# A change to a kernel

A Trainium2 kernel in Tile. Each change is traced through the code before it is run; then its result is given, and at the end why.

## The inputs

The reference program's inputs, by name, type and shape:

~~~text
x: float32 [8, 96, 64, 64]
L0_conv_ln1_w: float32 [96]
L0_conv_ln1_b: float32 [96]
L0_conv_in_proj_w: float32 [384, 96]
L0_conv_conv_w: float32 [192, 1, 3, 3]
L0_conv_conv_b: float32 [192]
L0_conv_x_proj_w: float32 [4, 38, 192]
L0_conv_dt_projs_w: float32 [4, 192, 6]
L0_conv_dt_projs_b: float32 [4, 192]
L0_conv_A_logs: float32 [4, 192, 16]
L0_conv_Ds: float32 [4, 192]
L0_conv_out_norm_w: float32 [192]
L0_conv_out_norm_b: float32 [192]
L0_conv_out_proj_w: float32 [96, 192]
L0_conv_skip_scale: float32 [96]
L0_conv_skip_scale2: float32 [96]
L0_conv_ln2_w: float32 [96]
L0_conv_ln2_b: float32 [96]
L0_conv_cab1_w: float32 [32, 96, 3, 3]
L0_conv_cab1_b: float32 [32]
L0_conv_cab2_w: float32 [96, 32, 3, 3]
L0_conv_cab2_b: float32 [96]
L0_conv_ca1_w: float32 [3, 96]
L0_conv_ca1_b: float32 [3]
L0_conv_ca2_w: float32 [96, 3]
L0_conv_ca2_b: float32 [96]
L1_attn_Wqkv: float32 [96, 288]
L1_attn_bqkv: float32 [288]
L1_attn_Wff: float32 [96, 96]
L1_attn_bff: float32 [96]
L1_ffn_W1: float32 [384, 96]
L1_ffn_b1: float32 [384]
L1_ffn_W2: float32 [96, 384]
L1_ffn_b2: float32 [96]
~~~

## The kernel

This version passes the check below. Parts that the changes do not touch are left out, as marked.

~~~python
from contextlib import ExitStack
from itertools import chain
import concourse.bass as bass
import concourse.tile as tile
from concourse import mybir
from concourse.masks import make_identity
from concourse._compat import with_exitstack
F32 = mybir.dt.float32
F16 = mybir.dt.float16
F8 = mybir.dt.float8e5
AF = mybir.ActivationFunctionType
ALU = mybir.AluOpType
AX = mybir.AxisListType
PSUM = bass.MemoryType.PSUM
DRAM = bass.MemoryType.DRAM
ENG = mybir.EngineType
B, C, HW = 8, 96, 64
L = HW * HW
DI, N, R = 192, 16, 6
T = 512
NC = L // T
G = 4
XD = 2 * (R + 2 * N)
HID = 384
W2 = HW + 2
WORK = 14
HB = 6
RATE = 1.125
LAG = (None, None)
@with_exitstack
def kernel_body(ctx: ExitStack, tc: tile.TileContext, a, out):
    nc = tc.nc
    P = 128
    ctx.enter_context(tc.manual_schedule(engines={ENG.PE, ENG.Activation, ENG.DVE, ENG.Pool, ENG.SP}))
    wp = ctx.enter_context(tc.tile_pool(name="weights", bufs=1))
    dram = ctx.enter_context(tc.tile_pool(name="scratch", bufs=2, space=DRAM))
    psum = ctx.enter_context(tc.tile_pool(name="psum", bufs=1, space=PSUM))
    BANKS = {"da": 3, "dt": 1, "f": 2, "y01": 1, "y2": 1}
    def bank(tag, name):
        return psum.tile([P, T], F32, tag=tag, name=name, bufs=BANKS[tag])
    ident = wp.tile([P, P], F32, name="ident")
    make_identity(nc, ident)
    def const(shape, value, name):
        t = wp.tile(shape, F32, name=name)
        nc.vector.memset(t, value)
        return t
# ... lines 47 to 49 left out
    def centering(n, m, diagonal, name):
        t = wp.tile([n, n if diagonal else P], F32, name=name)
        if diagonal:
            nc.vector.tensor_scalar(t, ident[:n, :n], 1.0 / m, None, ALU.subtract)
        else:
            nc.vector.memset(t, -1.0 / m)
        return t
# ... lines 57 to 60 left out
    halves = wp.tile([P, 64], F32, name="halves")
# ... lines 62 to 64 left out
    for base, mult, step in ((0, 1, -16), (15, -1, 16)):
        nc.gpsimd.affine_select(
            out=heads, in_=heads, compare_op=ALU.is_ge, fill=0.0, base=base,
            pattern=[[step, 6], [0, 16]], channel_multiplier=mult,
        )
    def into(t, src):
        nc.sync.dma_start(t, src)
        return t
    def load(name, shape):
        return into(wp.tile(shape, F32, name="w_" + name), a[name])
    xp_a = wp.tile([P, 2, XD], F32, name="xp_a")
    xp_b = wp.tile([P, 2, XD], F32, name="xp_b")
    cb_a = wp.tile([P, 1], F32, name="cb_a")
    cb_b = wp.tile([P, 1], F32, name="cb_b")
# ... lines 79 to 84 left out
    dt_w = wp.tile([P, 3, P], F32, name="dt_w")
# ... lines 86 to 91 left out
    wb = (load("wout01", [P, C]), wp.tile([P, C], F32, name="wout2"))
    wy = (wp.tile([P, C], F32, name="wy_a"), wp.tile([64, C], F32, name="wy_b"))
    skip2 = load("skip_scale2", [C, 1])
    cab1_b = wp.tile([P, 1], F32, name="cab1_b")
    for q in range(4):
        into(cab1_b[32 * q : 32 * q + 32], a["cab1_b"])
    cab2_w = wp.tile([C, 3, C], F32, name="cab2_w")
# ... lines 99 to 107 left out
    taps = wp.tile([C + 1, 9, DI], F32, name="taps")
    wz = wp.tile([C + 1, DI], F32, name="wz")
    cab1_w = wp.tile([C + 1, 9, 32], F32, name="cab1_w")
    dskip = wp.tile([C, C], F32, name="dskip")
    dd_a, dd_b = wp.tile([P, P], F32, name="dd_a"), wp.tile([64, 64], F32, name="dd_b")
    q8 = {}
    with tc.tile_pool(name="raw", bufs=1) as rp:
        def raw(name, shape):
            return into(rp.tile(shape, F32, name="raw_" + name), a[name])
        def quantized(name, shape, pool):
            q8[name] = pool.tile(shape, F8, name="q8_" + name)
            nc.vector.tensor_copy(q8[name], raw(name, shape), saturate=False)
            return q8[name]
        def widened(name, shape):
            t = wp.tile(shape, F32, name=name)
            nc.vector.tensor_copy(t, quantized(name, shape, rp))
            return t
# ... lines 125 to 127 left out
        def affine(w, b, srcs):
            m = rp.tile([C, C + 1], F32, name=w + "_m")
            nc.vector.tensor_scalar(m[:, 0:C], ident[:C, :C], raw(w, [C, 1]), None, ALU.mult)
            nc.vector.tensor_copy(m[:, C : C + 1], raw(b, [C, 1]))
            for dst, src in srcs:
                ps = bank("f", "fold")[: C + 1, : src.shape[1]]
                nc.tensor.matmul(ps, m, src, start=True, stop=True)
                nc.vector.tensor_copy(dst, ps)
        win_x = raw("win_x", [C, 3, P])
        wx0 = rp.tile([C, DI], F32, name="wx0")
        nc.vector.tensor_copy(wx0.rearrange("c (j d) -> c j d", j=3), win_x[:, :, 0:64])
        wx = rp.tile([C + 1, DI], F32, name="wx")
# ... lines 140 to 142 left out
        cwd = dram.tile([9, DI], F32, name="cwd", bufs=1)
        for j in range(3):
            into(cwd[:, 64 * j : 64 * j + 64], a["conv_w"][0:64, j, :].rearrange("p k -> k p"))
        cw = into(rp.tile([C + 1, 9, DI], F32, name="cw"), cwd.unsqueeze(0).to_broadcast([C + 1, 9, DI]))
        nc.vector.tensor_tensor(taps, cw, wx.unsqueeze(1).to_broadcast([C + 1, 9, DI]), ALU.mult)
        nc.vector.tensor_scalar(dskip, ident[:C, :C], raw("skip_scale", [C, 1]), None, ALU.mult)
        for name, dst, n in (("ds01", dd_a, P), ("ds2", dd_b, 64)):
            total = rp.tile([n, 1], F32, name="sum_" + name)
# ... lines 151 to 156 left out
        on_b2 = rp.tile([P, 1], F32, name="on_b2")
        for h in range(2):
            into(on_b2[64 * h : 64 * h + 64], a["on_b2"])
        nc.vector.tensor_scalar(wb[0], wb[0], raw("on_b01", [P, 1]), None, ALU.mult)
        nc.vector.tensor_scalar(wb[1], wb[1], on_b2, None, ALU.mult)
    pad = [wp.tile([C + 1, 8, W2], F32, name=f"pad{i}") for i in range(2)]
    for t in pad:
        nc.gpsimd.memset(t, 0.0)
        nc.gpsimd.memset(t[C : C + 1, :, 1 : HW + 1], 1.0)
    gm = wp.tile([P, 8, W2], F32, name="gm")
    nc.gpsimd.memset(gm, 0.0)
    dts = [wp.tile([P, T], F32, name=f"dts{i}") for i in range(2)]
    for t in dts:
        nc.vector.memset(t, 1.0)
    xnd = dram.tile([C + 1, W2, W2], F32, name="xnd", bufs=1)
    xld = dram.tile([C + 1, W2, W2], F32, name="xld", bufs=1)
    mid = dram.tile([32, W2, W2], F32, name="mid", bufs=1)
# ... lines 174 to 176 left out
    gram = wp.tile([C + 1, C + 1], F32, name="gram")
    totals = wp.tile([C, NC], F32, name="totals")
    sp = ctx.enter_context(tc.tile_pool(name="scan", bufs=2))
    fp = ctx.enter_context(tc.tile_pool(name="side", bufs=1))
    def work(name, p=P):
        return fp.tile([P, T], F32, tag="w", name=name, bufs=WORK)[:p]
    def windowed(ap):
        return ap.rearrange("p (w i j) -> p i w j", w=8, i=8)
    def raster(ap):
        return ap.rearrange("p (i w j) -> p i w j", i=8, w=8)
    def square(ap):
        return ap.rearrange("p (r w) -> p r w", r=8)
    def columns(ap, c):
        return ap.rearrange("p (h w i j) -> p w h j i", h=8, w=8, i=8)[:, c]
    def scanned(ap):
        return ap.rearrange("p (h j i) -> p h j i", h=8, j=8)
    def transposed(ap):
        return ap.rearrange("p (w i j) -> p w j i", w=8, i=8)
    def to_columns(t, c):
        return t.rearrange("d (w h e) -> d h w e", w=8, h=8)[:, c]
    def by_window(ap):
        return ap.rearrange("p (w e) -> p w e", w=8)
    def inner(im, r0):
        return im[:, r0 + 1 : r0 + 9, 1 : HW + 1]
    def rows2(img, r):
        return into(fp.tile([C + 1, 18, W2], F32, tag="im", name="im", bufs=2), img[:, r : r + 18, :])
    def inv_std(v, sign=1.0):
        r = work("rstd", C)
        nc.scalar.activation(r, v, AF.Ln, bias=eps[:C, :], scale=sign)
        nc.scalar.activation(r, r, AF.Exp, scale=-0.5)
        return r
    def norm(src):
        d = bank("f", "ctr")[:C, :]
        nc.tensor.matmul(d, cen_c, src, start=True, stop=True)
        yield from LAG
        sq = work("sq", C)
        nc.scalar.activation(sq, d, AF.Square)
        yield
        v = bank("f", "var")[:C, :]
        nc.tensor.matmul(v, ones_c, sq, start=True, stop=True)
        yield from LAG
        r = inv_std(v)
        yield from LAG
        return d, r
    def table(name):
        nc.scalar.preload_act_table_set(name)
    def front(b, s):
        s["zd"] = dram.tile([DI, L], F32, tag="zd", name="zd")
        s["base"] = dram.tile([C, L], F32, tag="base", name="base")
        s["u"] = [dram.tile([DI, L], F32, tag=f"u{p}", name=f"u{p}") for p in range(2)]
        s["y"] = [dram.tile([DI, L], F32, tag=f"y{p}", name=f"y{p}") for p in range(2)]
        s["xd"] = [dram.tile([XD, L], F32, tag=f"xd{p}", name=f"xd{p}") for p in range(2)]
        def xload(c):
            return into(work("x", C), a["x"][b, :, bass.ts(c, T)])
        x = xload(0)
        yield from LAG
        for c in range(NC):
            ahead = xload(c + 1) if c + 1 < NC else None
            d, r = yield from norm(x)
            xn = pad[c % 2]
            nc.vector.tensor_tensor(xn[0:C, :, 1 : HW + 1], square(d), square(r), ALU.mult)
            yield
            nc.sync.dma_start(xnd[:, 1 + 8 * c : 9 + 8 * c, :], xn)
            x = ahead
        yield
        def conv(jobs, lo, n):
            for k0 in range(0, 9, 3):
                for k in range(k0, k0 + 3):
                    dy, dx = divmod(k, 3)
                    for ps, im, r0 in jobs:
                        nc.tensor.matmul(
                            ps, taps[:, k, lo : lo + n], im[:, r0 + dy : r0 + dy + 8, dx : dx + HW],
                            start=k == 0, stop=k == 8,
                        )
                yield
        def silu(pre):
            table("silu_and_others")
            nc.scalar.activation(pre, pre, AF.Silu)
            table("natural_log_exp_and_others")
        def spill(dst, cs, pre):
            for q in range(2):
                nc.sync.dma_start(dst[0:P, cs[q]], pre[:, q, :])
                nc.sync.dma_start(dst[P:DI, cs[q]], pre[64 * q : 64 * q + 64, 2, :])
        for c0 in range(0, NC, 2):
            cs = (bass.ts(c0, T), bass.ts(c0 + 1, T))
            half = (slice(0, 64), slice(64, P))
            im = rows2(xnd, 8 * c0)
            x = [xload(c0), xload(c0 + 1)]
            pre = fp.tile([P, 3, T], F32, tag="pre", name="prez")
            yield from LAG
            for q in range(2):
                ps = bank("f", "z")
                nc.tensor.matmul(ps, wz[:, 0:P], inner(im, 8 * q), start=True, stop=True)
                yield from LAG
                nc.scalar.copy(pre[:, q, :], ps)
            ps = bank("f", "z")
            for q in range(2):
                nc.tensor.matmul(ps[half[q], :], wz[:, P:DI], inner(im, 8 * q), start=True, stop=True)
            yield from LAG
            nc.scalar.copy(pre[:, 2, :], ps)
            silu(pre)
            yield from LAG
            spill(s["zd"], cs, pre)
            for q in range(2):
                ps = bank("f", "base")[:C, :]
                nc.tensor.matmul(ps, dskip, x[q], start=True, stop=False)
                nc.tensor.matmul(ps, wb[0], pre[:, q, :], start=False, stop=False)
                nc.tensor.matmul(ps, wb[1][half[q], :], pre[half[q], 2, :], start=False, stop=True)
                yield from LAG
                ev = work("ev", C)
                nc.scalar.copy(ev, ps)
                yield
                nc.sync.dma_start(s["base"][:, cs[q]], ev)
            pre = fp.tile([P, 3, T], F32, tag="pre", name="preu")
            for q in range(2):
                ps = bank("f", "conv")
                yield from conv([(ps, im, 8 * q)], 0, P)
                yield
                nc.scalar.activation(windowed(pre[:, q, :]), raster(ps), AF.Identity, bias=cb_a)
            ps = bank("f", "conv")
            yield from conv([(ps[half[q], :], im, 8 * q) for q in range(2)], P, 64)
# ... lines 298 to 302 left out
            for i in range(3):
                col = work("col")
                nc.scalar.copy(scanned(col), transposed(pre[:, i, :]))
                yield from LAG
                for q, d in ((i, slice(0, P)),) if i < 2 else ((0, slice(P, DI)), (1, slice(P, DI))):
                    src = col if i < 2 else col[half[q]]
                    nc.sync.dma_start(to_columns(s["u"][1][d], c0 + q), by_window(src))
            for q in range(2):
                for p in range(2):
                    ps = bank("f", "xdbl")[:XD, :]
                    nc.tensor.matmul(ps, xp_a[:, p, :], pre[:, q, :], start=True, stop=False)
                    nc.tensor.matmul(ps, xp_b[half[q], p, :], pre[half[q], 2, :], start=False, stop=True)
                    yield from LAG
                    ev = work("ev", XD)
                    if p:
                        nc.scalar.copy(scanned(ev), transposed(ps))
                        yield
                        nc.sync.dma_start(to_columns(s["xd"][1], c0 + q), by_window(ev))
                    else:
                        nc.scalar.copy(ev, ps)
                        yield
                        nc.sync.dma_start(s["xd"][0][:, cs[q]], ev)
        yield
    def back_end(b, s):
        x1d = dram.tile([C, L], F32, tag="x1d", name="x1d", bufs=1)
        td = dram.tile([C, L], F32, tag="td", name="td", bufs=1)
        lnd = dram.tile([C + 1, L], F32, tag="lnd", name="lnd", bufs=1)
        def fetch(c):
            cs = bass.ts(c, T)
            return (
                into(work("ya"), s["y"][0][0:P, cs]), into(work("yb", 64), s["y"][0][P:DI, cs]),
                into(work("za"), s["zd"][0:P, cs]), into(work("zb", 64), s["zd"][P:DI, cs]),
                into(work("bs", C), s["base"][:, cs]),
            )
        def gated(c, got, ahead):
            ya, yb, za, zb, base = got
            sq, yz = (work("sqa"), work("sqb", 64)), (work("yza"), work("yzb", 64))
            for i, (n, w, z) in enumerate(((P, (cen_aa, cen_x[0:64, 0:P]), za), (64, (cen_x[:, 0:64], cen_bb), zb))):
                ps = bank("f", "dy")[:n, :]
                nc.tensor.matmul(ps, w[0], ya, start=True, stop=False)
                nc.tensor.matmul(ps, w[1], yb, start=False, stop=True)
                yield from LAG
                nc.scalar.activation(raster(sq[i]), windowed(ps), AF.Square)
                nc.vector.tensor_tensor(raster(yz[i]), windowed(ps), raster(z), ALU.mult)
                yield
            v = bank("f", "var")[:C, :]
            for i, n in enumerate((P, 64)):
                nc.tensor.matmul(v, cen_x[:n, 0:C], sq[i], start=i == 0, stop=i == 1)
            yield from LAG
            r = inv_std(v, -1.0)
            yield
            ps = bank("f", "attn")[:C, :]
            for i in range(2):
                nc.tensor.matmul(ps, wy[i], yz[i], start=i == 0, stop=i == 1)
            ahead.append(fetch(c + 1) if c + 1 < NC else None)
            yield from LAG
            x1 = work("x1", C)
            nc.vector.tensor_tensor(x1, ps, r, ALU.mult)
            nc.vector.tensor_tensor(x1, x1, base, ALU.add)
            yield
            nc.sync.dma_start(x1d[:, bass.ts(c, T)], x1)
            d, r = yield from norm(x1)
            xl = pad[c % 2]
            nc.vector.tensor_tensor(xl[0:C, :, 1 : HW + 1], square(d), square(r), ALU.mult)
            yield
            nc.sync.dma_start(xld[:, 1 + 8 * c : 9 + 8 * c, :], xl)
        def first_conv(h):
            im = [rows2(xld, 32 * h + 16 * i) for i in range(2)]
            yield from LAG + LAG
            ps = bank("f", "cab1")
            for k in range(9):
                dy, dx = divmod(k, 3)
                for q in range(4):
                    nc.tensor.matmul(
                        ps[32 * q : 32 * q + 32, :], cab1_w[:, k, :],
                        im[q // 2][:, 8 * (q % 2) + dy : 8 * (q % 2) + dy + 8, dx : dx + HW],
                        start=k == 0, stop=k == 8, tile_position=(0, 32 * q),
                    )
                yield
            yield
            table("gelu_and_others")
            nc.scalar.activation(gm[:, :, 1 : HW + 1], square(ps), AF.Gelu, bias=cab1_b)
            table("natural_log_exp_and_others")
            yield from LAG
            for q in range(4):
                r = 32 * h + 8 * q + 1
                nc.sync.dma_start(mid[:, r : r + 8, :], gm[32 * q : 32 * q + 32])
            yield
        for _ in range(14):
            yield
        got = fetch(0)
        yield from LAG
        for c in range(NC):
            ahead = []
            yield from gated(c, got, ahead)
            got = ahead[0]
            if c == 4:
                yield from first_conv(0)
        yield from first_conv(1)
        def shifted(c):
            full = fp.tile([C, 8, W2], F32, tag="m3", name="m3", bufs=2)
            for dy in range(3):
                into(full[32 * dy : 32 * dy + 32], mid[:, 8 * c + dy : 8 * c + dy + 8, :])
            return full
        m3 = shifted(0)
        yield from LAG + LAG
        for c in range(NC):
            ahead = shifted(c + 1) if c + 1 < NC else None
            ps = bank("f", "cab2")[:C, :]
            for dx in range(3):
                nc.tensor.matmul(ps, cab2_w[:, dx, :], m3[:, :, dx : dx + HW], start=dx == 0, stop=dx == 2)
            yield from LAG
            t = work("t", C)
            nc.scalar.activation(t, ps, AF.Identity, bias=cab2_b)
            yield
            nc.vector.tensor_reduce(totals[:, c : c + 1], t, AX.X, ALU.add)
            nc.sync.dma_start(td[:, bass.ts(c, T)], t)
            m3 = ahead
        def tx(c):
            cs = bass.ts(c, T)
            return into(work("t", C), td[:, cs]), into(work("x1", C), x1d[:, cs])
        ahead = tx(0)
        mean = fp.tile([C, 1], F32, tag="mean", name="mean")
        nc.vector.tensor_reduce(mean, totals, AX.X, ALU.add)
        nc.vector.tensor_scalar(mean, mean, 1.0 / L, None, ALU.mult)
        ps = bank("f", "ca1")[:3, 0:1]
        nc.tensor.matmul(ps, ca1_w, mean, start=True, stop=True)
        yield from LAG
        hid = fp.tile([3, 1], F32, tag="hid", name="hid")
        nc.scalar.activation(hid, ps, AF.Relu, bias=ca1_b)
        yield
        ps = bank("f", "ca2")[:C, 0:1]
        nc.tensor.matmul(ps, ca2_w, hid, start=True, stop=True)
        yield from LAG
        gate = fp.tile([C, 1], F32, tag="gate", name="gate")
        nc.scalar.activation(gate, ps, AF.Exp, bias=ca2_b, scale=-1.0)
# ... lines 439 to 442 left out
        for c in range(NC):
            t, x1 = ahead
            ahead = tx(c + 1) if c + 1 < NC else None
            nc.scalar.activation(x1, x1, AF.Copy, scale=skip2)
            yield
            nc.vector.scalar_tensor_tensor(t, t, gate, x1, ALU.mult, ALU.add)
            yield
            nc.sync.dma_start(x1d[:, bass.ts(c, T)], t)
            d, r = yield from norm(t)
            ln = work("ln", C + 1)
            nc.gpsimd.memset(ln[C : C + 1, :], 1.0)
            nc.vector.tensor_tensor(ln[0:C, :], d, r, ALU.mult)
            yield
            nc.sync.dma_start(lnd[:, bass.ts(c, T)], ln)
            ps = bank("f", "lnt")
            for i in range(4):
                nc.tensor.transpose(
                    ps[:, i * (C + 1) : (i + 1) * (C + 1)], ln[:, bass.ts(i, P)], ident[: C + 1, : C + 1]
                )
            yield from LAG
# ... lines 463 to 470 left out
            if c == 0:
                nc.vector.tensor_copy(gram, ps)
            else:
                nc.vector.tensor_tensor(gram, ps, gram, ALU.add)
        def lt(c):
            cs = bass.ts(c, T)
            return into(work("ln", C + 1), lnd[:, cs]), into(work("t", C), x1d[:, cs])
        ahead = lt(0)
        last = gram
        for w, lhs, n, name in (
            (wkv[:, 0:C], gram, C + 1, "gk"), (None, wkv[:, C : 2 * C], C, "vk"),
            (wff, None, C, "kvf"), (None, wq, C + 1, "qkvf"),
        ):
            ps = bank("f", name)[:n, :C]
            nc.tensor.matmul(ps, last if lhs is None else lhs, last if w is None else w, start=True, stop=True)
            yield from LAG
            last = fp.tile([n, C], F32, tag=name, name=name)
# ... lines 488 to 492 left out
        for c in range(NC):
# ... lines 494 to 501 left out
            x8 = fp.tile([C, T], F8, tag="x8", name="x8")
            nc.vector.tensor_tensor(x8, d, r, ALU.mult, saturate=False)
            yield
            h16 = fp.tile([P, 3, T], F16, tag="h16", name="h16")
            h8 = fp.tile([P, 3, T], F8, tag="h8", name="h8")
            for f in range(3):
                ps = bank("f", "ff1")
                nc.tensor.matmul(ps, w1[:, bass.ts(f, P)], x8, start=True, stop=True)
                yield from LAG
                nc.scalar.copy(h16[:, f, :], ps)
                nc.scalar.activation(h16[:, f, :], h16[:, f, :], AF.Relu, bias=b1[:, f : f + 1])
            yield
            nc.scalar.activation(h8, h16, AF.Copy, saturate=False)
            yield
            ps = bank("f", "ff2")[:C, :]
            for f in range(3):
                nc.tensor.matmul(ps, w2[:, f, :], h8[:, f, :], start=f == 0, stop=f == 2)
            yield from LAG
            o16 = fp.tile([C, T], F16, tag="o16", name="o16")
            nc.scalar.copy(o16, ps)
            nc.scalar.activation(o16, o16, AF.Identity, bias=b2)
            yield
            nc.gpsimd.tensor_tensor(t, t, o16, ALU.add)
            yield from LAG
            nc.sync.dma_start(out[b, :, bass.ts(c, T)], t)
        yield
    def states(u, what, g):
        t = sp.tile([P, G, T], F32, tag="bc"[what], name="bc"[what])
        r0 = u.back * (XD // 2) + what * N + g * 2 * G
        src = u.s["xd"][u.pair][r0 : r0 + 2 * G, bass.ts(u.c, T)].rearrange("(m h) l -> h m l", h=2)
        for h in range(2):
            nc.sync.dma_start(t[64 * h : 64 * h + 64], src[h].unsqueeze(0).to_broadcast([64, G, T]))
        u.bc[what, g] = t
    def fetched(u):
        cs = bass.ts(u.c, T)
        r0 = u.back * (XD // 2) + 2 * N
        u.dts = dts[u.i % 2][32 * u.k : 32 * u.k + R + 1]
        nc.sync.dma_start(u.dts[0:R, :], u.s["xd"][u.pair][r0 : r0 + R, cs])
        u.du = sp.tile([P, 3, T], F32, tag="du", name="du")
        u.delta = sp.tile([P, 3, T], F32, tag="delta", name="delta")
        for h in range(2):
            nc.sync.dma_start(
                u.du[64 * h : 64 * h + 64], u.s["u"][u.pair][:, cs].rearrange("(j d) l -> d j l", j=3)
            )
    def steps(u, j):
        ps = bank("dt", "dt")
        nc.tensor.matmul(ps, dt_w[32 * u.k : 32 * u.k + R + 1, j, :], u.dts, start=True, stop=True)
        yield from LAG
        e = sp.tile([P, T], F32, tag="e", name="e")
        nc.scalar.activation(e, ps, AF.Abs)
        nc.scalar.activation(e, e, AF.Exp, scale=-1.0)
        yield
        nc.scalar.activation(e, e, AF.Ln, bias=one)
        yield from LAG
        nc.vector.scalar_tensor_tensor(u.delta[:, j, :], ps, 0.0, e, ALU.max, ALU.add)
        nc.gpsimd.tensor_tensor(u.du[:, j, :], u.delta[:, j, :], u.du[:, j, :], ALU.mult)
    def ahead_of(u):
        fetched(u)
        yield from LAG + LAG
        for j in range(3):
            yield from steps(u, j)
    class Unit:
        pass
    units = []
    for b in range(out.shape[0]):
        s = {"b": b}
        for pair in (1, 0):
# ... lines 569 to 575 left out
    TILES = [(g, j) for g in range(2) for j in range(3)]
    def inputs(u, n):
        g, j = TILES[n]
        hb = u.hb[n] = sp.tile([P, G, T], F32, tag="hb", name="hb", bufs=HB)
        nc.gpsimd.tensor_tensor(hb, u.bc[0, g], u.du[:, j, :].unsqueeze(1).to_broadcast([P, G, T]), ALU.mult)
    def before(u):
        src = u.s["u"][1] if u.k == 1 else u.s["y"][u.pair]
        cs = bass.ts(u.c, T)
        u.plain = [
            into(sp.tile([n, T], F32, tag=f"u{n}", name=f"u{n}", bufs=1), src[lo : lo + n, cs])
            for lo, n in ((0, P), (P, 64))
        ]
    def sums(u, ns):
        if ns[0] == 0:
            u.p = (bank("y01", "p01"), bank("y2", "p2"))
        at = (u.p[0][0:64, :], u.p[0][64:128, :], u.p[1][0:64, :])
        for m in range(G):
            for n in ns:
                g, j = TILES[n]
                nc.tensor.matmul(
                    at[j], halves, u.hb[n][:, m, :], start=g == 0 and m == 0, stop=False, skip_group_check=True
                )
        if ns[-1] == 5:
            mine = (dd_a, dd_b) if u.k == 1 else (ident, ident[0:64, 0:64])
            for ps, w, x in zip((u.p[0], u.p[1][0:64, :]), mine, u.plain):
                nc.tensor.matmul(ps, w, x, start=False, stop=True, skip_group_check=True)
    def gather(u):
        yt = []
        for ps, n in ((u.p[0], P), (u.p[1][0:64, :], 64)):
            t = work("yt", n)
            if u.k == 3:
                nc.scalar.copy(transposed(t), scanned(ps))
            else:
                nc.scalar.copy(t, ps)
            yt.append(t)
        return yt
    def put(u, yt):
        dst = u.s["y"][1 if u.k == 1 else 0]
        for t, d in zip(yt, (slice(0, P), slice(P, DI))):
            if u.k == 3:
                nc.sync.dma_start(to_columns(dst[d], u.c), by_window(t))
            else:
                nc.sync.dma_start(dst[d, bass.ts(u.c, T)], t)
    def drained(*steps):
        for g in steps:
            for _ in g:
                pass
    table("natural_log_exp_and_others")
    drained(front(0, units[0].s))
    drained(ahead_of(units[0]))
    for what in range(2):
        for g in range(2):
            states(units[0], what, g)
    inputs(units[0], 0)
    inputs(units[0], 1)
    side, coming, carry, credit = iter(()), iter(()), None, 0.0
    old = None
    kept = []
    for u in units:
        last = units[u.i - 1] if u.i else None
        after = units[u.i + 1] if u.i + 1 < len(units) else None
        if u.new:
            drained(side)
            b = u.s["b"]
            side = chain(
                back_end(b - 1, last.s) if b else (), front(b + 1, units[u.i + 32].s) if after and b + 1 < out.shape[0] else ()
            )
        if after:
            if after.new:
                drained(side)
            coming = ahead_of(after)
        if u.start:
            carry = sp.tile([P, 24], F32, tag="carry", name="carry")
        for n, (g, j) in enumerate(TILES):
            hb, at = u.hb[n], 0 if u.back else T - 1
            banked = n % 2 == 0
            for m in range(G):
# ... lines 653 to 662 left out
                if banked:
                    nc.vector.tensor_tensor(hb[:, m, :], da, u.bc[1, g][:, m, :], ALU.mult)
                    kept.append(lambda col=col, da=da, at=at: nc.scalar.copy(col, da[:, at : at + 1]))
                else:
                    kept.append(lambda: None)
                if m == 1:
                    if old:
                        old()
                        old = None
                    if n + 2 < 6:
                        inputs(u, n + 2)
                    elif after:
                        inputs(after, n - 4)
                if m == 2:
                    if n == 3:
                        sums(u, (0, 1))
                    elif n == 4:
                        sums(u, (2,))
                    elif n == 0 and last:
                        sums(last, (3, 4))
                    elif n == 1 and last:
                        sums(last, (5,))
                if m == 3:
                    if n == 1:
                        if last:
                            states(u, 1, 1)
                        if after:
                            states(after, 0, 0)
                    elif n == 2:
                        if last:
                            put(last, last.yt)
                    elif n == 3:
                        before(u)
                    elif n == 4 and after:
                        states(after, 0, 1)
                        states(after, 1, 0)
                if m == 0 and n == 2 and last:
                    last.yt = gather(last)
                next(coming, None)
                credit += RATE
                while credit >= 1:
                    credit -= 1
                    next(side, None)
            if not banked:
                def old(u=u, g=g, j=j, hb=hb, carry=carry, at=at):
                    nc.scalar.copy(
                        carry[:, 8 * j + g * G : 8 * j + g * G + G].unsqueeze(2), hb[:, :, at : at + 1]
                    )
                    nc.gpsimd.tensor_tensor(hb, hb, u.bc[1, g], ALU.mult)
        drained(coming)
    old()
    sums(u, (3, 4))
    sums(u, (5,))
    put(u, gather(u))
    drained(side)
    drained(back_end(out.shape[0] - 1, u.s))
def _layouts(i):
    import numpy as np
    def conv(name):
        return np.asarray(i["L0_conv_" + name])
    def twice(v):
        v = v.reshape(v.shape[:-1] + (3, 1, 64))
        return np.broadcast_to(v, v.shape[:-2] + (2, 64)).reshape(v.shape[:-3] + (3, 128))
    w_in = conv("in_proj_w")
    xp = conv("x_proj_w")
    xp = np.concatenate([xp[:, R:], xp[:, :R]], axis=1)
    xp = np.stack([np.concatenate([xp[p], xp[p + 2]], axis=0) for p in range(2)])
    al = conv("A_logs").reshape(4, 3, 64, 8, 2)
    ds = conv("Ds").T
    wqkv, bqkv = np.asarray(i["L1_attn_Wqkv"]), np.asarray(i["L1_attn_bqkv"])
    aug = np.concatenate([wqkv, bqkv[None]], axis=0)
    col = lambda v: np.asarray(v).reshape(-1, 1)
    return {
        "x": np.asarray(i["x"]).reshape(B, C, L),
        "ln1_w": col(conv("ln1_w")), "ln1_b": col(conv("ln1_b")),
        "win_x": twice(w_in[:DI].T), "win_z": w_in[DI:].T,
        "conv_w": twice(conv("conv_w").reshape(DI, 9).T).transpose(2, 1, 0),
        "conv_b": twice(conv("conv_b")).T,
        "x_proj": xp.reshape(2, XD, 3, 64).transpose(3, 0, 2, 1),
        "dt_w": twice(conv("dt_projs_w").transpose(2, 0, 1)),
        "dt_b": twice(conv("dt_projs_b")).transpose(2, 0, 1),
        "a_logs": al.transpose(4, 2, 0, 1, 3).reshape(128, 4, 3, 8),
        "ds01": ds[:128], "ds2": ds[128:],
        "on_w01": col(conv("out_norm_w")[:128]), "on_w2": col(conv("out_norm_w")[128:]),
        "on_b01": col(conv("out_norm_b")[:128]), "on_b2": col(conv("out_norm_b")[128:]),
        "wout01": conv("out_proj_w").T[:128], "wout2": conv("out_proj_w").T[128:],
        "skip_scale": col(conv("skip_scale")), "skip_scale2": col(conv("skip_scale2")),
        "ln2_w": col(conv("ln2_w")), "ln2_b": col(conv("ln2_b")),
        "cab1_w": conv("cab1_w").reshape(32, C, 9).transpose(1, 2, 0), "cab1_b": col(conv("cab1_b")),
        "cab2_w": conv("cab2_w").reshape(C, 32, 9).transpose(1, 2, 0), "cab2_b": col(conv("cab2_b")),
        "ca1_w": conv("ca1_w").T, "ca1_b": col(conv("ca1_b")),
        "ca2_w": conv("ca2_w").T, "ca2_b": col(conv("ca2_b")),
        "wkv": aug[:, C:], "wq": aug[:, :C].T,
        "wff": i["L1_attn_Wff"], "bff": col(i["L1_attn_bff"]),
        "w1": np.asarray(i["L1_ffn_W1"]).T,
        "w2": np.asarray(i["L1_ffn_W2"]).T.reshape(3, 128, C).transpose(1, 0, 2),
        "b1": np.asarray(i["L1_ffn_b1"]).reshape(3, 128).T, "b2": col(i["L1_ffn_b2"]),
    }
def kernel(**inputs):
# ... lines 762 to 766 left out
    for name, v in _layouts(inputs).items():
        v = np.ascontiguousarray(v)
        arrays[f"in_{name}_dram"] = v
        args[name] = nc.dram_tensor(f"in_{name}_dram", v.shape, mybir.dt.from_np(v.dtype), kind="ExternalInput").ap()
    out = nc.dram_tensor("out_0_dram", (B, C, HW * HW), F32, kind="ExternalOutput").ap()
# ... lines 772 to 776 left out
~~~

## The check

Each version is built for the chip and then run in the instruction-level simulator with its race detector on. The run must end, and the outputs must be finite and agree with the reference within bounds. A version can fail by a data race, a semaphore race, a deadlock, NaN or inf, wrong values, a read of memory that it has not written, or a refusal by the build. The simulator fills memory that was never written with NaN and refuses most reads of bytes that still belong to an earlier tile. Tile gives a tile its slot at its first write; tiles of one tag take their slots in the order in which the code first writes them, while other ready work may be reordered; a deadlock over slots is found when the kernel is built. The race detector takes semaphore waits and drains, with what follows from them, as order. Queue order serves between TensorE's matmuls and transposes, except in the row-tile case below; on another engine it does not order a compute instruction's write after an earlier compute instruction's read, whatever the distance. It also counts as data races, when nothing orders them, two engines on one PSUM bank and 32-partition quadrant, reads included; two matmuls from different row tiles of one tiling mode into one bank and quadrant; and two Pool instructions in which different Q7 cores both read or both write the same 16 partitions, the cores being counted from each operand's start partition. A wait on an engine's compute instruction covers its earlier compute instructions. Most reads of SBUF or PSUM bytes last written under another tensor's name are refused, padding included.

## Change 1, to the kernel above

~~~diff
--- before.py
+++ after.py
@@ -22,11 +22,13 @@
 G = 4
 XD = 2 * (R + 2 * N)
 HID = 384
+WAIT = (None,) * 12
 W2 = HW + 2
 WORK = 14
 HB = 6
-RATE = 1.125
-LAG = (None, None)
+HOLD = 4
+RATE = 1.6
+LAG = (None,) * 3
 @with_exitstack
 def kernel_body(ctx: ExitStack, tc: tile.TileContext, a, out):
     nc = tc.nc
@@ -70,6 +72,14 @@
     def into(t, src):
         nc.sync.dma_start(t, src)
         return t
+    clock, stores = [0], []
+    def store(dst, src):
+        stores.append((clock[0] + HOLD, dst, src))
+    def tick():
+        clock[0] += 1
+        while stores and stores[0][0] <= clock[0]:
+            _, dst, src = stores.pop(0)
+            nc.sync.dma_start(dst, src)
     def load(name, shape):
         return into(wp.tile(shape, F32, name="w_" + name), a[name])
     xp_a = wp.tile([P, 2, XD], F32, name="xp_a")
@@ -163,6 +173,9 @@
     for t in pad:
         nc.gpsimd.memset(t, 0.0)
         nc.gpsimd.memset(t[C : C + 1, :, 1 : HW + 1], 1.0)
+    lns = [wp.tile([C + 1, T], F32, name=f"ln{i}") for i in range(2)]
+    for t in lns:
+        nc.gpsimd.memset(t, 1.0)
     gm = wp.tile([P, 8, W2], F32, name="gm")
     nc.gpsimd.memset(gm, 0.0)
     dts = [wp.tile([P, T], F32, name=f"dts{i}") for i in range(2)]
@@ -200,11 +213,11 @@
         return im[:, r0 + 1 : r0 + 9, 1 : HW + 1]
     def rows2(img, r):
         return into(fp.tile([C + 1, 18, W2], F32, tag="im", name="im", bufs=2), img[:, r : r + 18, :])
-    def inv_std(v, sign=1.0):
-        r = work("rstd", C)
+    def inv_std(r, v, sign=1.0):
         nc.scalar.activation(r, v, AF.Ln, bias=eps[:C, :], scale=sign)
+        yield
         nc.scalar.activation(r, r, AF.Exp, scale=-0.5)
-        return r
+        yield from LAG
     def norm(src):
         d = bank("f", "ctr")[:C, :]
         nc.tensor.matmul(d, cen_c, src, start=True, stop=True)
@@ -215,8 +228,8 @@
         v = bank("f", "var")[:C, :]
         nc.tensor.matmul(v, ones_c, sq, start=True, stop=True)
         yield from LAG
-        r = inv_std(v)
-        yield from LAG
+        r = work("rstd", C)
+        yield from inv_std(r, v)
         return d, r
     def table(name):
         nc.scalar.preload_act_table_set(name)
@@ -229,14 +242,13 @@
         def xload(c):
             return into(work("x", C), a["x"][b, :, bass.ts(c, T)])
         x = xload(0)
-        yield from LAG
+        yield from WAIT
         for c in range(NC):
             ahead = xload(c + 1) if c + 1 < NC else None
             d, r = yield from norm(x)
             xn = pad[c % 2]
             nc.vector.tensor_tensor(xn[0:C, :, 1 : HW + 1], square(d), square(r), ALU.mult)
-            yield
-            nc.sync.dma_start(xnd[:, 1 + 8 * c : 9 + 8 * c, :], xn)
+            store(xnd[:, 1 + 8 * c : 9 + 8 * c, :], xn)
             x = ahead
         yield
         def conv(jobs, lo, n):
@@ -255,20 +267,24 @@
             table("natural_log_exp_and_others")
         def spill(dst, cs, pre):
             for q in range(2):
-                nc.sync.dma_start(dst[0:P, cs[q]], pre[:, q, :])
-                nc.sync.dma_start(dst[P:DI, cs[q]], pre[64 * q : 64 * q + 64, 2, :])
+                store(dst[0:P, cs[q]], pre[:, q, :])
+                store(dst[P:DI, cs[q]], pre[64 * q : 64 * q + 64, 2, :])
+        half = (slice(0, 64), slice(64, P))
+        def pair(c0):
+            return rows2(xnd, 8 * c0), [xload(c0), xload(c0 + 1)]
+        yield from (None,) * HOLD
+        ahead = pair(0)
+        yield from WAIT
         for c0 in range(0, NC, 2):
             cs = (bass.ts(c0, T), bass.ts(c0 + 1, T))
-            half = (slice(0, 64), slice(64, P))
-            im = rows2(xnd, 8 * c0)
-            x = [xload(c0), xload(c0 + 1)]
+            im, x = ahead
             pre = fp.tile([P, 3, T], F32, tag="pre", name="prez")
-            yield from LAG
             for q in range(2):
                 ps = bank("f", "z")
                 nc.tensor.matmul(ps, wz[:, 0:P], inner(im, 8 * q), start=True, stop=True)
                 yield from LAG
                 nc.scalar.copy(pre[:, q, :], ps)
+                yield
             ps = bank("f", "z")
             for q in range(2):
                 nc.tensor.matmul(ps[half[q], :], wz[:, P:DI], inner(im, 8 * q), start=True, stop=True)
@@ -277,6 +293,7 @@
             silu(pre)
             yield from LAG
             spill(s["zd"], cs, pre)
+            yield
             for q in range(2):
                 ps = bank("f", "base")[:C, :]
                 nc.tensor.matmul(ps, dskip, x[q], start=True, stop=False)
@@ -285,8 +302,8 @@
                 yield from LAG
                 ev = work("ev", C)
                 nc.scalar.copy(ev, ps)
-                yield
-                nc.sync.dma_start(s["base"][:, cs[q]], ev)
+                store(s["base"][:, cs[q]], ev)
+            ahead = pair(c0 + 2) if c0 + 2 < NC else None
             pre = fp.tile([P, 3, T], F32, tag="pre", name="preu")
             for q in range(2):
                 ps = bank("f", "conv")
@@ -306,7 +323,7 @@
                 yield from LAG
                 for q, d in ((i, slice(0, P)),) if i < 2 else ((0, slice(P, DI)), (1, slice(P, DI))):
                     src = col if i < 2 else col[half[q]]
-                    nc.sync.dma_start(to_columns(s["u"][1][d], c0 + q), by_window(src))
+                    store(to_columns(s["u"][1][d], c0 + q), by_window(src))
             for q in range(2):
                 for p in range(2):
                     ps = bank("f", "xdbl")[:XD, :]
@@ -316,12 +333,10 @@
                     ev = work("ev", XD)
                     if p:
                         nc.scalar.copy(scanned(ev), transposed(ps))
-                        yield
-                        nc.sync.dma_start(to_columns(s["xd"][1], c0 + q), by_window(ev))
+                        store(to_columns(s["xd"][1], c0 + q), by_window(ev))
                     else:
                         nc.scalar.copy(ev, ps)
-                        yield
-                        nc.sync.dma_start(s["xd"][0][:, cs[q]], ev)
+                        store(s["xd"][0][:, cs[q]], ev)
         yield
     def back_end(b, s):
         x1d = dram.tile([C, L], F32, tag="x1d", name="x1d", bufs=1)
@@ -349,26 +364,23 @@
             for i, n in enumerate((P, 64)):
                 nc.tensor.matmul(v, cen_x[:n, 0:C], sq[i], start=i == 0, stop=i == 1)
             yield from LAG
-            r = inv_std(v, -1.0)
-            yield
             ps = bank("f", "attn")[:C, :]
             for i in range(2):
                 nc.tensor.matmul(ps, wy[i], yz[i], start=i == 0, stop=i == 1)
             ahead.append(fetch(c + 1) if c + 1 < NC else None)
-            yield from LAG
+            r = work("rstd", C)
+            yield from inv_std(r, v, -1.0)
             x1 = work("x1", C)
             nc.vector.tensor_tensor(x1, ps, r, ALU.mult)
             nc.vector.tensor_tensor(x1, x1, base, ALU.add)
-            yield
-            nc.sync.dma_start(x1d[:, bass.ts(c, T)], x1)
+            store(x1d[:, bass.ts(c, T)], x1)
             d, r = yield from norm(x1)
             xl = pad[c % 2]
             nc.vector.tensor_tensor(xl[0:C, :, 1 : HW + 1], square(d), square(r), ALU.mult)
-            yield
-            nc.sync.dma_start(xld[:, 1 + 8 * c : 9 + 8 * c, :], xl)
+            store(xld[:, 1 + 8 * c : 9 + 8 * c, :], xl)
         def first_conv(h):
             im = [rows2(xld, 32 * h + 16 * i) for i in range(2)]
-            yield from LAG + LAG
+            yield from WAIT
             ps = bank("f", "cab1")
             for k in range(9):
                 dy, dx = divmod(k, 3)
@@ -379,35 +391,34 @@
                         start=k == 0, stop=k == 8, tile_position=(0, 32 * q),
                     )
                 yield
-            yield
+            yield from LAG
             table("gelu_and_others")
             nc.scalar.activation(gm[:, :, 1 : HW + 1], square(ps), AF.Gelu, bias=cab1_b)
             table("natural_log_exp_and_others")
             yield from LAG
             for q in range(4):
                 r = 32 * h + 8 * q + 1
-                nc.sync.dma_start(mid[:, r : r + 8, :], gm[32 * q : 32 * q + 32])
-            yield
-        for _ in range(14):
+                store(mid[:, r : r + 8, :], gm[32 * q : 32 * q + 32])
+            yield
+        for _ in range(32):
             yield
         got = fetch(0)
-        yield from LAG
+        yield from WAIT
         for c in range(NC):
             ahead = []
             yield from gated(c, got, ahead)
             got = ahead[0]
-            if c == 4:
+            if c == 5:
                 yield from first_conv(0)
-        yield from first_conv(1)
         def shifted(c):
             full = fp.tile([C, 8, W2], F32, tag="m3", name="m3", bufs=2)
             for dy in range(3):
                 into(full[32 * dy : 32 * dy + 32], mid[:, 8 * c + dy : 8 * c + dy + 8, :])
             return full
         m3 = shifted(0)
-        yield from LAG + LAG
+        yield from WAIT
         for c in range(NC):
-            ahead = shifted(c + 1) if c + 1 < NC else None
+            ahead = shifted(c + 1) if c + 1 < NC and c != 2 else None
             ps = bank("f", "cab2")[:C, :]
             for dx in range(3):
                 nc.tensor.matmul(ps, cab2_w[:, dx, :], m3[:, :, dx : dx + HW], start=dx == 0, stop=dx == 2)
@@ -416,11 +427,17 @@
             nc.scalar.activation(t, ps, AF.Identity, bias=cab2_b)
             yield
             nc.vector.tensor_reduce(totals[:, c : c + 1], t, AX.X, ALU.add)
-            nc.sync.dma_start(td[:, bass.ts(c, T)], t)
+            store(td[:, bass.ts(c, T)], t)
+            if c == 2:
+                yield from first_conv(1)
+                yield from (None,) * HOLD
+                ahead = shifted(c + 1)
+                yield from WAIT
             m3 = ahead
         def tx(c):
             cs = bass.ts(c, T)
             return into(work("t", C), td[:, cs]), into(work("x1", C), x1d[:, cs])
+        yield from (None,) * HOLD
         ahead = tx(0)
         mean = fp.tile([C, 1], F32, tag="mean", name="mean")
         nc.vector.tensor_reduce(mean, totals, AX.X, ALU.add)
@@ -446,14 +463,11 @@
             nc.scalar.activation(x1, x1, AF.Copy, scale=skip2)
             yield
             nc.vector.scalar_tensor_tensor(t, t, gate, x1, ALU.mult, ALU.add)
-            yield
-            nc.sync.dma_start(x1d[:, bass.ts(c, T)], t)
+            store(x1d[:, bass.ts(c, T)], t)
             d, r = yield from norm(t)
-            ln = work("ln", C + 1)
-            nc.gpsimd.memset(ln[C : C + 1, :], 1.0)
+            ln = lns[c % 2]
             nc.vector.tensor_tensor(ln[0:C, :], d, r, ALU.mult)
-            yield
-            nc.sync.dma_start(lnd[:, bass.ts(c, T)], ln)
+            store(lnd[:, bass.ts(c, T)], ln)
             ps = bank("f", "lnt")
             for i in range(4):
                 nc.tensor.transpose(
@@ -475,6 +489,7 @@
         def lt(c):
             cs = bass.ts(c, T)
             return into(work("ln", C + 1), lnd[:, cs]), into(work("t", C), x1d[:, cs])
+        yield from (None,) * HOLD
         ahead = lt(0)
         last = gram
         for w, lhs, n, name in (
@@ -509,21 +524,23 @@
                 nc.tensor.matmul(ps, w1[:, bass.ts(f, P)], x8, start=True, stop=True)
                 yield from LAG
                 nc.scalar.copy(h16[:, f, :], ps)
+                yield
                 nc.scalar.activation(h16[:, f, :], h16[:, f, :], AF.Relu, bias=b1[:, f : f + 1])
             yield
             nc.scalar.activation(h8, h16, AF.Copy, saturate=False)
-            yield
+            yield from LAG
             ps = bank("f", "ff2")[:C, :]
             for f in range(3):
                 nc.tensor.matmul(ps, w2[:, f, :], h8[:, f, :], start=f == 0, stop=f == 2)
             yield from LAG
             o16 = fp.tile([C, T], F16, tag="o16", name="o16")
             nc.scalar.copy(o16, ps)
+            yield
             nc.scalar.activation(o16, o16, AF.Identity, bias=b2)
             yield
             nc.gpsimd.tensor_tensor(t, t, o16, ALU.add)
             yield from LAG
-            nc.sync.dma_start(out[b, :, bass.ts(c, T)], t)
+            store(out[b, :, bass.ts(c, T)], t)
         yield
     def states(u, what, g):
         t = sp.tile([P, G, T], F32, tag="bc"[what], name="bc"[what])
@@ -538,7 +555,6 @@
         u.dts = dts[u.i % 2][32 * u.k : 32 * u.k + R + 1]
         nc.sync.dma_start(u.dts[0:R, :], u.s["xd"][u.pair][r0 : r0 + R, cs])
         u.du = sp.tile([P, 3, T], F32, tag="du", name="du")
-        u.delta = sp.tile([P, 3, T], F32, tag="delta", name="delta")
         for h in range(2):
             nc.sync.dma_start(
                 u.du[64 * h : 64 * h + 64], u.s["u"][u.pair][:, cs].rearrange("(j d) l -> d j l", j=3)
@@ -546,18 +562,21 @@
     def steps(u, j):
         ps = bank("dt", "dt")
         nc.tensor.matmul(ps, dt_w[32 * u.k : 32 * u.k + R + 1, j, :], u.dts, start=True, stop=True)
-        yield from LAG
+        yield
+        yield
         e = sp.tile([P, T], F32, tag="e", name="e")
         nc.scalar.activation(e, ps, AF.Abs)
+        yield
         nc.scalar.activation(e, e, AF.Exp, scale=-1.0)
         yield
         nc.scalar.activation(e, e, AF.Ln, bias=one)
-        yield from LAG
+        yield
         nc.vector.scalar_tensor_tensor(u.delta[:, j, :], ps, 0.0, e, ALU.max, ALU.add)
+        yield
         nc.gpsimd.tensor_tensor(u.du[:, j, :], u.delta[:, j, :], u.du[:, j, :], ALU.mult)
+        yield
     def ahead_of(u):
-        fetched(u)
-        yield from LAG + LAG
+        u.delta = sp.tile([P, 3, T], F32, tag="delta", name="delta")
         for j in range(3):
             yield from steps(u, j)
     class Unit:
@@ -599,29 +618,24 @@
             mine = (dd_a, dd_b) if u.k == 1 else (ident, ident[0:64, 0:64])
             for ps, w, x in zip((u.p[0], u.p[1][0:64, :]), mine, u.plain):
                 nc.tensor.matmul(ps, w, x, start=False, stop=True, skip_group_check=True)
-    def gather(u):
-        yt = []
-        for ps, n in ((u.p[0], P), (u.p[1][0:64, :], 64)):
-            t = work("yt", n)
-            if u.k == 3:
-                nc.scalar.copy(transposed(t), scanned(ps))
-            else:
-                nc.scalar.copy(t, ps)
-            yt.append(t)
-        return yt
-    def put(u, yt):
-        dst = u.s["y"][1 if u.k == 1 else 0]
-        for t, d in zip(yt, (slice(0, P), slice(P, DI))):
-            if u.k == 3:
-                nc.sync.dma_start(to_columns(dst[d], u.c), by_window(t))
-            else:
-                nc.sync.dma_start(dst[d, bass.ts(u.c, T)], t)
+    def gather(u, i):
+        ps, d = ((u.p[0], slice(0, P)), (u.p[1][0:64, :], slice(P, DI)))[i]
+        t = work("yt", ps.shape[0])
+        dst = u.s["y"][1 if u.k == 1 else 0][d]
+        if u.k == 3:
+            nc.scalar.copy(transposed(t), scanned(ps))
+            store(to_columns(dst, u.c), by_window(t))
+        else:
+            nc.scalar.copy(t, ps)
+            store(dst[:, bass.ts(u.c, T)], t)
     def drained(*steps):
         for g in steps:
             for _ in g:
-                pass
+                tick()
     table("natural_log_exp_and_others")
-    drained(front(0, units[0].s))
+    drained(front(0, units[0].s), iter((None,) * HOLD))
+    fetched(units[0])
+    fetched(units[1])
     drained(ahead_of(units[0]))
     for what in range(2):
         for g in range(2):
@@ -641,8 +655,6 @@
                 back_end(b - 1, last.s) if b else (), front(b + 1, units[u.i + 32].s) if after and b + 1 < out.shape[0] else ()
             )
         if after:
-            if after.new:
-                drained(side)
             coming = ahead_of(after)
         if u.start:
             carry = sp.tile([P, 24], F32, tag="carry", name="carry")
@@ -666,39 +678,41 @@
                 else:
                     kept.append(lambda: None)
                 if m == 1:
-                    if old:
-                        old()
-                        old = None
                     if n + 2 < 6:
                         inputs(u, n + 2)
                     elif after:
                         inputs(after, n - 4)
-                if m == 2:
-                    if n == 3:
-                        sums(u, (0, 1))
-                    elif n == 4:
-                        sums(u, (2,))
-                    elif n == 0 and last:
+                    if old:
+                        old()
+                        old = None
+                at_slot = 4 * n + m
+                if at_slot == 16:
+                    sums(u, (0, 1))
+                elif at_slot == 18:
+                    sums(u, (2,))
+                elif last:
+                    if at_slot == 2:
                         sums(last, (3, 4))
-                    elif n == 1 and last:
+                    elif at_slot == 10:
                         sums(last, (5,))
-                if m == 3:
-                    if n == 1:
-                        if last:
-                            states(u, 1, 1)
-                        if after:
-                            states(after, 0, 0)
-                    elif n == 2:
-                        if last:
-                            put(last, last.yt)
-                    elif n == 3:
-                        before(u)
-                    elif n == 4 and after:
+                    elif at_slot in (12, 13):
+                        gather(last, at_slot - 12)
+                    elif at_slot == 7:
+                        states(u, 1, 1)
+                if at_slot == 19:
+                    before(u)
+                if after:
+                    if at_slot == 8:
+                        states(after, 0, 0)
+                    elif at_slot == 20:
                         states(after, 0, 1)
                         states(after, 1, 0)
-                if m == 0 and n == 2 and last:
-                    last.yt = gather(last)
+                    elif at_slot == 21 and u.i + 2 < len(units):
+                        if units[u.i + 2].new:
+                            drained(side)
+                        fetched(units[u.i + 2])
                 next(coming, None)
+                tick()
                 credit += RATE
                 while credit >= 1:
                     credit -= 1
@@ -713,9 +727,10 @@
     old()
     sums(u, (3, 4))
     sums(u, (5,))
-    put(u, gather(u))
+    gather(u, 0)
+    gather(u, 1)
     drained(side)
-    drained(back_end(out.shape[0] - 1, u.s))
+    drained(back_end(out.shape[0] - 1, u.s), iter((None,) * HOLD))
 def _layouts(i):
     import numpy as np
     def conv(name):
~~~

### Trace

1. Hunks in order.
   - Constants: WAIT of 12, HOLD of 4, RATE 1.6, LAG of 3.
   - `store`/`tick`: a FIFO of postponed DMAs on the sync queue.
   - `lns`: two persistent [97, 512] tiles.
   - `inv_std` becomes a generator; `norm` takes tag "w" for `r`.
   - `front`: stores to `xnd`, `zd`, `base`, `u`, `xd` are postponed; `pair` prefetches.
   - `back_end`: stores to `x1d`, `xld`, `mid`, `td`, `lnd`, `out` are postponed; `first_conv(0)` runs after c = 5, `first_conv(1)` after cab2's c = 2.
   - `fetched` moves two units ahead; `steps` gets single yields.
   - `gather` absorbs `put`; sums, states and before move to other slots.
   - `tick()` runs once per slot; the tail drains extra.

2. What is the time unit of HOLD? `store` records `clock[0] + HOLD`, and `tick` alone advances the clock. In `drained`, one tick follows each generator step. In the main loop, one `tick()` runs per slot, but `while credit >= 1` advances `side` 1.6 times per slot. Four side yields there are about 2.5 ticks. A read behind a `yield from (None,) * HOLD` may therefore be issued before the store it needs. Tile derives dependencies from traced order, so such a read gets the old bytes, and the later store is merely ordered after it. Each read is checked against this.

3. `xnd`: `pair(0)` reads rows 0 to 17, from chunks 0, 1 and 2; only chunk 7's store can be pending. `pair(6)` reads rows 48 to 65 and comes dozens of steps later. `xld`: `first_conv(0)` after c = 5 reads rows 0 to 33; row 33 is chunk 4's first, stored one whole `gated` (about 26 steps) earlier. `first_conv(1)` reads up to row 65, after WAIT and three cab2 trips. All close.

4. `td`, `x1d`, `lnd`: `tx(0)` and `lt(0)` read chunk 0, seven trips old. Later prefetches also trail by several trips. These close.

5. `y`: gather at slots 12 and 13 stores with due clocks reached at the ticks of slots 15 and 16. `before(u)` reads at slot 19. `fetch(0)` comes after 32 yields, at about slot 20. Both come after the stores.

6. `mid`: does `shifted(3)` see `first_conv(1)`? The group dy = 2 reads `mid[:, 26:34]`, so its last row is 33. `first_conv(1)` with q = 0 has r = 32 + 1 = 33 and stores rows 33 to 40. So row 33 comes from exactly that store. Steps: the stores are queued in side step k, then `yield`; four HOLD yields follow; `ahead = shifted(c + 1)` runs in step k + 5.

7. Slots for five steps at 1.6 per slot: with credit starting at 0 the slots hold steps {1}, {2,3}, {4}, {5,6}, {7,8}, {9}, {10,11}, {12}, {13,14}. From step 1 to 6: slot 1 to 4, three ticks. 2 to 7: three. 3 to 8: three. 4 to 9: three. 5 to 10, 6 to 11, 7 to 12: three. 8 to 13: four. Only one phase of eight gives the four ticks that the due clock needs; in the others the read is issued with row 33 still in the list.

8. Can the lucky phase always hold? `back_end(b - 1)` starts at slot 768·b, that is after about 1228.8·b steps: 1228, 2457, 3686, with residues 4, 1, 6 modulo 8. The same step within `back_end` thus meets different phases, so most images fail. `first_conv(1)` lies some 300 to 335 steps in, well before any `drained(side)`; it runs in the main loop. Only the last image, drained at one tick per step, is clearly safe.

9. What is in row 33 then? `mid` is one tile made once for all images, so it holds the previous image's row 33, or for the first image whatever lines 174 to 176 (left out) put there. A zero fill gives finite wrong data; an unfilled interior would be NaN. For the images after the first the data are finite and belong to another image. cab2's dy = 2 taps for image row 31 are then wrong across 64 columns, and `t` enters `totals`, the gate and the output.

10. Another place with the same shape: `drained(side)` then `fetched(units[u.i + 2])` for a new image has no HOLD. If `front` ends inside that drain, the last `xd[1]` store is still queued. `to_columns(xd[1], 7)` writes a 64-column piece of every chunk, chunk 0 included. The step total is close to the 1185 available at unit 30, slot 21, and lines are left out, so this one is possible only.

11. Slots and rings. "pre" has bufs=1: the postponed spill of `prez` is issued four ticks later, and `preu` is first written about eleven steps (about seven slots) later, so no cycle. `hb` with HB = 6: at slot 1 the live ones are last's 3, 4, 5 and u's 0, 1, 2; slot 2 sums 3 and 4; `sums(last, (5,))` at slot 10 precedes `inputs(u, 5)` at 13; `sums(u, (0, 1))` at 16 precedes `inputs(after, 0)` at 17. Six suffice.

12. `du` with two buffers: `fetched(u + 2)` at slot 21 follows `inputs(u, 5)` at 13. `dts[u.i % 2]` was last read during unit u − 1. Bank "y01" is reallocated at slot 16, after both gathers. `states(u, 1, 1)` at slot 7 follows last's `old` at slot 1 and precedes n = 3. `lns` has row 96 set to 1 by memset, and `tensor_tensor` writes rows 0 to 95. The "f" bank holds `v` and `attn` at once, two as allowed. These close.

13. Weighing: the stale `mid` row 33 occurs in most images whatever the hardware schedule, because it is fixed by trace order. Dependencies are tracked, so no race is reported. The mismatch is finite unless the unseen fill leaves row 33 unwritten; it touches one row's third of the taps, so its size against the bound is the doubt. The `xd` case is second and would also give finite wrong values. Forecast: wrong values, with some chance that the bound absorbs them.

Verdict before the run: it gives wrong values (chance of passing: 23 in 100).

### Result

The version produced NaN or inf.

~~~text
NonfiniteError: xd1_13253 has 384 nan elements, 12.5%
~~~

## Trying a fix

Step 10 found it: in `xd1_13253`, 384 NaN of 3072 elements are 6 dt rows times 64 columns, chunk 7's piece in a 512-column fetch. The drain before `fetched` must outlast `HOLD`; steps 6 to 8's `mid` wait likewise must last `HOLD` ticks, so both get `held()`.

~~~diff
--- before.py
+++ after.py
@@ -81,4 +81,8 @@
             _, dst, src = stores.pop(0)
             nc.sync.dma_start(dst, src)
+    def held():
+        due = clock[0] + HOLD
+        while clock[0] < due:
+            yield
     def load(name, shape):
         return into(wp.tile(shape, F32, name="w_" + name), a[name])
@@ -431,5 +435,5 @@
             if c == 2:
                 yield from first_conv(1)
-                yield from (None,) * HOLD
+                yield from held()
                 ahead = shifted(c + 1)
                 yield from WAIT
@@ -710,5 +714,5 @@
                     elif at_slot == 21 and u.i + 2 < len(units):
                         if units[u.i + 2].new:
-                            drained(side)
+                            drained(side, held())
                         fetched(units[u.i + 2])
                 next(coming, None)
~~~

`held()` ends only when the clock has advanced by `HOLD` since it began, so every store queued before it is traced before the following read. Both the `xd` fetch and `shifted(3)` then see their writes. The `mid` wait takes a few more side steps, which shifts the later phases against the work slots, and the drain absorbs any overflow. A fault hidden in left-out lines or a slot deadlock remains possible, but neither seems likely. Chance of passing: 84 in 100.

The patched version passed the check.

The run confirms `drained(side, held())` as the cure: four ticks now pass before `fetched`. The patched version was not run on a chip. No run tested either hunk alone, and the `mid` hunk rests on the trace's count. The price is some more waiting in `side`; the postponed stores stay. The other `yield from (None,) * HOLD` lines in generators still count steps; chunk 0's age protects `tx(0)` and `lt(0)`, and `held()` would be sturdier.

## Why change 1 failed

The deciding rule comes from the code and from how Tile works: a DMA that has not been traced cannot be waited for, since dependencies follow the traced order. A store in the list is therefore no store to a read traced before its release. Before the change `front` issued its DMAs directly, so each was traced before `drained(side)` returned. A chip would be harmed too: it would read whatever bytes lay there.

The trace in hindsight. Step 10 found the place, and with lines left out "possible only" was as far as its step total could go. The false step is 13, which ranked this fault second and said it "would also give finite wrong values". It assumed that the early read of `xd` returns old finite data; the result shows NaN in the missing piece. The neighbouring `drained(front(0, units[0].s), iter((None,) * HOLD))` shows the missing idiom.

Steps 6 to 8, the early read of `mid` row 33, recount correctly: five steps at 1.6 give three ticks in seven of eight phases. That fault would stay silent until the comparison if the rows are filled; no run shows it. The patched version lacks it, since `held()` waits on `clock[0]` and not on steps.

To carry over. When stores are moved into a list that a clock releases, check at every place where a generator is drained or waits that enough ticks follow its last store before the first read of those bytes, counting ticks and steps separately.
